# A change to a kernel

A Trainium2 kernel in raw Bass. Each change is traced through the code before it is run; then its result is given, and at the end why.

## The inputs

From the reference program:

~~~python
kernel_name = 'mk_adaln_d1_jaxref_r8_bc00a9'
~~~

The reference program's inputs, by name, type and shape:

~~~text
L0_attn_hidden_states: float32 [8, 512, 128]
L0_attn_Wq: float32 [128, 128]
L0_attn_bq: float32 [128]
L0_attn_Wk: float32 [128, 128]
L0_attn_bk: float32 [128]
L0_attn_Wv: float32 [128, 128]
L0_attn_bv: float32 [128]
L0_attn_Wo: float32 [128, 128]
L0_attn_bo: float32 [128]
L0_attn_rel_emb: float32 [257, 8]
L0_attn_M: float32 [16, 8, 8]
L0_attn_z: float32 [16, 8]
L0_attn_gate_alpha: float32 []
L0_ffn_gate_w: float32 [32, 128]
L0_ffn_gate_bias: float32 [32]
L0_ffn_w_gate: float32 [32, 64, 128]
L0_ffn_w_up: float32 [32, 64, 128]
L0_ffn_w_down: float32 [32, 128, 64]
L0_ffn_sh_gate: float32 [128, 128]
L0_ffn_sh_up: float32 [128, 128]
L0_ffn_sh_down: float32 [128, 128]
L0_c: float32 [8, 128]
L0_wmod: float32 [128, 768]
~~~

## The kernel

This version passes the check below. Parts that the changes do not touch are left out, as marked.

~~~python
from contextlib import ExitStack
import numpy as np
import concourse.bass as bass
from concourse import mybir
F32 = mybir.dt.float32
BF16 = mybir.dt.bfloat16
F32R = mybir.dt.float32r
ALU = mybir.AluOpType
ACT = mybir.ActivationFunctionType
AX_X = mybir.AxisListType.X
P = 128
B, S, D = 8, 512, 128
H, HD = 16, 8
HP = H // 2
KB = S // P
QG = 32
NG = S // QG
MAX_REL = 128
SLOT = 64
PIECES = [(0, 0), (0, 1), (0, 2), (1, 0), (1, 1), (2, 0)]
MROW = HD * len(PIECES)
TW = 2 * S
E, I, G = 32, 64, 8
TOPG, TOPK = 4, 8
BLK = E * I // P
BIG = 3.0e38
SCORE_SCALE = float(1.0 / np.sqrt(np.float32(HD)))
NT = 3
NPAIR = 2
SHARED = 2
TREES = 10
QL = 16
NL = S // QL
TAIL_BANK, OUT_BANK = 6, 3
MAX_BANK = (TAIL_BANK, 3)
UNIT = 8
NU = KB * NG // UNIT
QU = QG * UNIT
NGATED = 3
NINNER = 3
NSPREAD = 4
ONE = 1
VP = 9
PREP_LINKS, OUT_LINKS, ROUTE_LINKS = 18, 5, 17
PART_LINKS = (4, 3, 3, 2, 5, 0)
def tile_of(n):
    half, rest = divmod(n, KB * NG // 2)
    return rest // UNIT, half * UNIT + rest % UNIT
def near_columns(u):
    qb = u * QL // P
    return P * max(qb - 1, 0), P * min(qb + 2, KB)
def shared(b):
    return b < SHARED
def by_act(u):
    return u < 3 * TREES and u % 3 > 0
def pair_of(b, u):
    return 2 * (u % 3) if shared(b) else 2 * (u % NPAIR)
def near(kb, g):
    return abs(kb - g * QG // P) <= 1
def build(nc, a, out):
    ctx = ExitStack()
    with ctx:
        def sb(name, shape, dt=F32):
            return ctx.enter_context(nc.sbuf_tensor(name, shape, dt))
        def sem(name):
            return ctx.enter_context(nc.semaphore(name))
        ident = sb("ident", [P, P])
        identb = sb("identb", [P, P], BF16)
        wq, wk, wv, wo = (sb(n, [P, D]) for n in ("wq", "wk", "wv", "wo"))
        bq, bk = sb("bq", [P, 1]), sb("bk", [P, 1])
        bv, bo = sb("bv", [P, D]), sb("bo", [P, 1])
        mod_all = sb("mod_all", [P, 7, B])
        mod_mag = sb("mod_mag", [P, 2, B])
        mz = sb("mz", [P, D + H])
        gate, one_minus_gate = sb("gate", [P, 1]), sb("one_minus_gate", [P, 1])
        gate_in = sb("gate_in", [P, 1])
        minus_half = sb("minus_half", [P, KB])
        rel = sb("rel", [P, TW], BF16)
        rel_lead = sb("rel_lead", [P, TW], BF16)
        rel_far = sb("rel_far", [P, 2])
        own = sb("own", [P, HD])
        ownb = sb("ownb", [P, HD], BF16)
        piece_mask = sb("piece_mask", [P, 2])
        w_router = sb("w_router", [P, E])
        b_router = sb("b_router", [P, E])
        wg_hi, wg_lo, wu_hi, wu_lo = (
            sb(n, [P, BLK + 1, P], F32R) for n in ("wg_hi", "wg_lo", "wu_hi", "wu_lo"))
        wd = sb("wd", [P, BLK + 1, P])
        spread = sb("spread", [P, NSPREAD, S])
        x_pre = sb("x_pre", [P, KB, D])
        v_new = x_pre
        mod_pre = sb("mod_pre", [P, 2])
        stats = sb("stats", [P, KB, 6])
        mean_var = sb("mean_var", [P, KB, 2])
        rstd = sb("rstd", [P, KB])
        h_t = sb("h_t", [P, S])
        q_t, k_t = sb("q_t", [P, S]), sb("k_t", [P, S])
        rest = sb("rest", [P, S])
        q_pc, k_pc, far_pc = (sb(n, [P, 3, S], BF16) for n in ("q_pc", "k_pc", "far_pc"))
        q_even, q_odd = sb("q_even", [P, 3, S], BF16), sb("q_odd", [P, 3, S], BF16)
        q_lead = sb("q_lead", [P, HD, S // HD], BF16)
        sigma = sb("sigma", [P, S])
        linear = [sb(n, [P, KB, D]) for n in ("linear_even", "linear_odd")]
        linear_den = sb("linear_den", [P, KB, H])
        lead = sb("lead", [P, HP, S // HD], BF16)
        content_op = sb("content_op", [P, S // HD, HP, HD], BF16)
        rel_op = sb("rel_op", [P, S // HD, HP, HD], BF16)
        col_max = sb("col_max", [P, 2, 2, NL // 2], BF16)
        max_rows = sb("max_rows", [NL, 2, P], BF16)
        v_ones = sb("v_ones", [P, KB, VP * (H - 1) + 32])
        v_heads = v_ones[:, :, 0:VP * H].rearrange("p n (h m) -> p n h m", m=VP)
        kst = sb("kst", [P, HP, S], BF16)
        kst_far = sb("kst_far", [P, HP, S], BF16)
        qst = sb("qst", [P, 2, HP, S], BF16)
        qrel = sb("qrel", [P, H, S], BF16)
        probs = sb("probs", [P, 2, H, QU])
        spare = probs[:].rearrange("p a h q -> p (a h q)")
        ctx_t = spare[:, 0:4 * S].rearrange("p (a q) -> p a q", a=4)
        comb_t, attn_t, h2_t = ctx_t[:, 0, :], ctx_t[:, 1, :], ctx_t[:, 3, :]
        h2_nat = spare[:, 2 * S:3 * S].rearrange("p (n d) -> p n d", d=D)
        comb = spare[:, 4 * S:5 * S].rearrange("p (n d) -> p n d", d=D)
        x_res = spare[:, 5 * S:6 * S].rearrange("p (n d) -> p n d", d=D)
        gated = spare[:, 6 * S:9 * S].rearrange("p (a q) -> p a q", a=NGATED)
        silu_g = spare[:, 9 * S:11 * S].rearrange("p (a q) -> p a q", a=2)
        inner = spare[:, 11 * S:14 * S].rearrange("p (a q) -> p a q", a=NINNER)
        y_t = h_t[:]
        lead_copies = spread[:].rearrange("p a q -> p (a q)").bitcast(BF16).rearrange("p (g r k) -> p g r k", g=2, k=S)
        combine_t = sb("combine_t", [E, S])
        h2_hi, h2_lo = sb("h2_hi", [P, S], F32R), sb("h2_lo", [P, S], F32R)
        mod_post = sb("mod_post", [P, 5])
        den_inv = sb("den_inv", [P, KB * H])
        x1, x_keep = sb("x1", [P, KB, D]), sb("x_keep", [P, KB, D])
        mod_y = sb("mod_y", [P, 1])
        score = sb("score", [P, KB, E])
        biased = sb("biased", [P, KB, E])
        pair_hi, pair_lo = sb("pair_hi", [P, KB * G, 2]), sb("pair_lo", [P, KB * G, 2])
        top1, top2 = sb("top1", [P, KB * G]), sb("top2", [P, KB * G])
        low_hi, hi_lo = sb("low_hi", [P, KB * G]), sb("hi_lo", [P, KB * G])
        group_sum = sb("group_sum", [P, KB, G + 4])
        group_top = sb("group_top", [P, KB, 8])
        group_left = sb("group_left", [P, KB, G + 4])
        group_mask = sb("group_mask", [P, KB, G])
        masked = sb("masked", [P, KB, E])
        expert_top = sb("expert_top", [P, KB, 8])
        expert_left = sb("expert_left", [P, KB, E])
        chosen = masked
        weight = sb("weight", [P, KB, E])
        combine = weight
        weight_sum = sb("weight_sum", [P, KB])
        rel32 = spare[:, 0:TW]
        rel_lead32 = spare[:, TW:2 * TW]
        wmod = spare[:, 2 * TW:2 * TW + 6 * D]
        c_t = spare[:, 2 * TW + 6 * D:2 * TW + 6 * D + B]
        silu_c = spare[:, 2 * TW + 6 * D + B:2 * TW + 6 * D + 2 * B]
        rel_rest = rel_lead32
        rel_piece = wmod[:, 0:TW // 2].bitcast(BF16)
        stage = spread[:].rearrange("p a q -> p (a q)").rearrange("p (n i) -> p n i", i=P)
        last_gate, last_up = x_keep[:, 0, :], x_keep[:, 1, :]
        ps = ctx.enter_context(nc.psum_tensor("ps", [P, 8, 512], F32))
        bank = [ps[:, n, :] for n in range(8)]
        k_dram = nc.dram_tensor("k_rows", [2, len(PIECES), D, S], BF16, kind="Internal").ap()
        q_dram = nc.dram_tensor("q_rows", [3, len(PIECES), D, S], BF16, kind="Internal").ap()
        max_dram = nc.dram_tensor("max_rows_by_slot", [2, HP, S], BF16, kind="Internal").ap()
        combine_dram = nc.dram_tensor("combine_rows", [E, S], F32, kind="Internal").ap()
        lead_dram = nc.dram_tensor("q_lead_rows", [HD, D, S // HD], BF16, kind="Internal").ap()
        mod_in, experts_hi = sem("mod_in"), sem("experts_hi")
        first_in, tables_in, experts_in = sem("first_in"), sem("tables_in"), sem("experts_in")
        fills_in = sem("fills_in")
        experts_lo, up_in, max_copied, tree_chain = sem("experts_lo"), sem("up_in"), sem("max_copied"), sem("tree_chain")
        pool_set, vec_set, masks_ready, rel_lead_ready = (
            sem(n) for n in ("pool_set", "vec_set", "masks_ready", "rel_lead_ready"))
        consts_chain, consts_ready = sem("consts_chain"), sem("consts_ready")
        silu_c_done, gate_act, mod_mm = sem("silu_c_done"), sem("gate_act"), sem("mod_mm")
        lead_copied, lead_stored, max_stored = sem("lead_copied"), sem("lead_stored"), sem("max_stored")
        x_in, var_done, rstd_done, h_done, h_turned, h_t_done = (
            sem(n) for n in ("x_in", "var_done", "rstd_done", "h_done", "h_turned", "h_t_done"))
        q_mm, k_mm, v_mm, q_biased, k_biased, v_new_done = (
            sem(n) for n in ("q_mm", "k_mm", "v_mm", "q_biased", "k_biased", "v_new_done"))
        q_pieces_done, k_pieces_done, far_pieces_done, q_copies_done = (
            sem(n) for n in ("q_pieces_done", "k_pieces_done", "far_pieces_done", "q_copies_done"))
        copies_stored = sem("copies_stored")
        pieces_stored, lead_in, stacks_in = sem("pieces_stored"), sem("lead_in"), sem("stacks_in")
        neg_part_done, neg_exp_done, sigma_done, linear_mm, linear_halves = (
            sem(n) for n in ("neg_part_done", "neg_exp_done", "sigma_done", "linear_mm", "linear_halves"))
        prep_chain, out_chain, route_chain = sem("prep_chain"), sem("out_chain"), sem("route_chain")
        content_ready, rel_ready, scores_a, group_maxima, col_max_turned, max_rows_done, max_in = (
            sem(n) for n in ("content_ready", "rel_ready", "scores_a", "group_maxima", "col_max_turned", "max_rows_done", "max_in"))
        handed_over, scores_b, exps, pv_done = (sem(n) for n in ("handed_over", "scores_b", "exps", "pv_done"))
        res_in, ctx_copied_a, ctx_copied_v, ctx_turned = (
            sem(n) for n in ("res_in", "ctx_copied_a", "ctx_copied_v", "ctx_turned"))
        comb_done, comb_turned, comb_t_done, attn_mm, attn_t_done, attn_turned, residual_done = (
            sem(n) for n in ("comb_done", "comb_turned", "comb_t_done", "attn_mm", "attn_t_done", "attn_turned",
                             "residual_done"))
        var2_done, rstd2_done, h2_done, h2_turned, h2_t_done, h2_split = (
            sem(n) for n in ("var2_done", "rstd2_done", "h2_done", "h2_turned", "h2_t_done", "h2_split"))
        logits_done, sigmoid_done, combine_done, combine_turned, combine_t_done = (
            sem(n) for n in ("logits_done", "sigmoid_done", "combine_done", "combine_turned", "combine_t_done"))
        combine_stored = sem("combine_stored")
        spread_in = [sem(f"spread_in_{n}") for n in range(NSPREAD)]
        gate_mm, up_mm, silu_done, gated_done, inner_done, down_mm = (
            sem(n) for n in ("gate_mm", "up_mm", "silu_done", "gated_done", "inner_done", "down_mm"))
        y_t_done, y_turned, x2_done, stored = (sem(n) for n in ("y_t_done", "y_turned", "x2_done", "stored"))
        kept, h2_rounded = sem("kept"), sem("h2_rounded")
        carried = [h_done, x2_done, q_copies_done, stacks_in, content_ready, rel_ready, scores_b, pieces_stored, copies_stored, scores_a,
                   col_max_turned, max_in, exps, pv_done, comb_done, sigma_done, h_turned, far_pieces_done,
                   stored, linear_halves, linear_mm, handed_over, lead_copied, lead_stored,
                   max_stored, inner_done]
        mod_loads = [(c_t, a["c"]), (wmod, a["wmod"]), (bo[:], a["bo"])]
        first_loads = [
            (ident[:], a["ident"]), (wq[:], a["wq"]), (wk[:], a["wk"]),
            (wv[:], a["wv"]), (bq[:], a["bq"]), (bk[:], a["bk"]), (bv[:], a["bv"].partition_broadcast(P)),
            (gate_in[:], a["gate_alpha"].partition_broadcast(P)), (mz[:], a["mz"]), (rel_far[:], a["rel_far"]),
            (own[:], a["own"]),
        ]
        unused = [slice(SLOT * s + MROW, SLOT * (s + 1)) for s in range(2)]
        fills = []
        for s, rows in enumerate(unused):
            fills += [(qrel[rows, HP * t:HP * (t + 1), :].rearrange("p h q -> p (h q)").bitcast(F32),
                       a["zeros"][0:SLOT - MROW]) for t in range(2)]
            fills += [(dst[rows].rearrange("p a q -> p (a q)").bitcast(F32), a["ones"]) for dst in (kst, kst_far)]
        table_loads = [
            (rel_lead32, a["rel_lead"]), (rel32, a["rel"]), (piece_mask[:], a["piece_mask"]), (wo[:], a["wo"]),
            (w_router[:], a["w_router"]),
            (b_router[:], a["b_router"].partition_broadcast(P)),
        ]
        expert_loads = [(stage, a["wg"][:, 0:BLK, :]), (last_gate, a["wg"][:, BLK, :]), (last_up, a["wu"][:, BLK, :]),
                        (wd[:], a["wd"])]
        RUNS = [(0, 3, 0, 0), (3, 2, 1, 0), (5, 1, 2, 0)]
        N_STACK = 10
        N_STORES = 2 * len(RUNS)
        N_COPIES = 3 * len(RUNS)
        N_OPS = 4
        TURN_H, MM_Q, MM_K, MM_V, EXP_NEG, MM_LIN0, MM_LIN1 = 18, 21, 26, 34, 37, 50, 54
        PE_AT = dict(context=0, comb=5, attn=8, attn_turn=11, h2=20, route=23)
        ACT_AT = dict(comb=5, attn=8, h2=20, route=23)
        DVE_AT = dict(comb=2, hand=2, residual=11, norm=16, route=(25, 28, 31, 34, 37, 40))
        TURN_C = 58
        FIRST_AT = dict(comb=5, attn=11, attn_turn=17, residual=17, norm=23, h2=29, route=35)
        TURN_OUT = 2
        OUT_BLOCK, KEEP_BLOCK = 1, 6
        LEADS = [0] + [2] * 16
        LEAD_AT = [sum(LEADS[:k]) for k in range(len(LEADS) + 1)]
        if LEAD_AT[-1] != NL:
            raise ValueError(f"NL is {LEAD_AT[-1]}")
        TURN_AT = (9, len(LEADS))
        FIRST_BLOCK = 0
        SECOND_NORM = 5
        LEADS_FIRST = 2
        SLOTS = FIRST_BLOCK + BLK + 2
        VALUES = {3: (0, 1), 7: (2, 3)}
        POOL_SETS, VEC_SETS = 3, 4
        FIRST_MAXIMA = (8, 16)
        LINEAR_AT = 12
        TURN_EARLY = 20
        EXPERTS_AT = (11, 59)
        TABLE_AT = (17, 20, 23, 26)
        def at(b, steps, name):
            return steps[name] if b > 0 or name == "comb" else FIRST_AT[name]
        def max_bank(b, half):
            return 7 if b == 1 and half == 0 else MAX_BANK[half]
        block = ctx.enter_context(nc.Block())
        @block.sync
        def _(sp):
            def load(pairs, done):
                for dst, src in pairs:
                    sp.dma_start(dst, src).then_inc(done, 16)
            def load_x(b):
                sp.dma_start(x_pre[:], a["x"][bass.ds(b, 1)].rearrange("o (n p) d -> p (o n) d", p=P)
                             ).then_inc(x_in, 16)
            def load_for_output(b):
                sp.wait_ge(pv_done, ONE + 4 * NU * (b + 1))
                sp.nop(nofuse=True)
                sp.dma_start(x_res, a["x"][bass.ds(b, 1)].rearrange("o (n p) d -> p (o n) d", p=P)).then_inc(res_in, 16)
            def store_rows(to, pieces, of_keys, done):
                for r, n, pq, pk in RUNS:
                    rows = pieces[:, pk:pk + n, :] if of_keys else pieces[:, pq:pq + 1, :].broadcast_to([P, n, S])
                    sp.dma_start(to[r:r + n].rearrange("r p q -> p r q"), rows).then_inc(done, 16)
            def lead_trip(b):
                sp.wait_ge(lead_stored, ONE + 16 * (b + 1))
                sp.nop(nofuse=True)
                sp.wait_ge(rel_ready, ONE + N_OPS * b)
                sp.dma_start(lead[:].rearrange("p a j -> p (a j)"),
                             lead_dram.rearrange("i (r a) j -> r i (a j)", a=HP)).then_inc(lead_in, 16)
            def load_stack(s, to, source, half):
                sp.dma_start(to[SLOT * s:SLOT * s + MROW].rearrange("p a q -> p (a q)"),
                             source.rearrange("r (s d a) q -> s d r (a q)", s=2, d=HD)[half]).then_inc(stacks_in, 16)
            def store_pieces(b, first=False):
                sp.wait_ge(stacks_in, ONE + 16 * N_STACK * b)
                sp.nop(nofuse=True)
                sp.wait_ge(lead_copied, ONE + b + 1)
                sp.dma_start(lead_dram.rearrange("i p j -> p i j"), q_lead[:]).then_inc(lead_stored, 16)
                if first:
                    lead_trip(b)
                sp.wait_ge(q_pieces_done, b + 1)
                store_rows(q_dram[0], q_pc[:], False, pieces_stored)
                sp.wait_ge(k_pieces_done, b + 1)
                store_rows(k_dram[0], k_pc[:], True, pieces_stored)
                if not first:
                    lead_trip(b)
                else:
                    load(fills, fills_in)
                if first:
                    sp.wait_ge(pieces_stored, ONE + 16 * N_STORES)
                    sp.nop(nofuse=True)
                    sp.wait_ge(vec_set, VEC_SETS)
                    for s in range(2):
                        load_stack(s, qst[:, s], q_dram[0], s)
                        load_stack(s, kst[:], k_dram[0], s)
                sp.wait_ge(q_copies_done, ONE + 2 * b + 2)
                store_rows(q_dram[1], q_even[:], False, copies_stored)
                store_rows(q_dram[2], q_odd[:], False, copies_stored)
                sp.wait_ge(far_pieces_done, ONE + b + 1)
                store_rows(k_dram[1], far_pc[:], True, copies_stored)
            def load_stacks(b, fed=None, first=False):
                sp.wait_ge(pieces_stored, ONE + 16 * N_STORES * (b + 1))
                sp.nop(nofuse=True)
                sp.wait_ge(copies_stored, ONE + 16 * N_COPIES * (b + 1))
                sp.nop(nofuse=True)
                sp.wait_ge(scores_b, ONE + KB * NG * b)
                def spread_next(i):
                    if fed is not None:
                        load_spread(fed, NSPREAD + i)
                for s in range(2):
                    if not first:
                        load_stack(s, qst[:, s], q_dram[0], s)
                        spread_next(5 * s)
                        load_stack(s, kst[:], k_dram[0], s)
                        spread_next(5 * s + 1)
                    load_stack(s, kst_far[:], k_dram[1], s)
                    spread_next(5 * s + 2)
                    for t in range(2):
                        load_stack(s, qrel[:, HP * t:HP * (t + 1), :], q_dram[1 + s], t)
                        spread_next(5 * s + 3 + t)
                if fed is not None:
                    for n in range(NSPREAD + N_STACK, BLK):
                        load_spread(fed, n)
            def load_maxima(b, half):
                columns = slice(half * S // 2, (half + 1) * S // 2)
                sp.wait_ge(max_in, ONE + 32 * (2 * b + half))
                sp.nop(nofuse=True)
                sp.wait_ge(max_rows_done, 2 * b + half + 1)
                for s in range(2):
                    sp.dma_start(max_dram[s, :, columns].rearrange("a (u x) -> u a x", x=QL),
                                 max_rows[NL // 2 * s:NL // 2 * (s + 1), half, :].rearrange("u (a x) -> u a x", a=HP)
                                 ).then_inc(max_stored, 16)
                sp.wait_ge(max_stored, ONE + 32 * (2 * b + half + 1))
                sp.nop(nofuse=True)
                for s in range(2):
                    sp.dma_start(qst[SLOT * s + MROW:SLOT * s + MROW + 1, s, :, columns],
                                 max_dram[s:s + 1, :, columns]).then_inc(max_in, 16)
            def store_combine(f):
                sp.wait_ge(combine_t_done, f + 1)
                if f > 0:
                    sp.nop(nofuse=True)
                    sp.wait_ge(inner_done, ONE + BLK * f)
                sp.dma_start(combine_dram, combine_t[:]).then_inc(combine_stored, 16)
                sp.wait_ge(combine_stored, 16 * (f + 1))
            def load_spread(f, n):
                if BLK * f + n >= NSPREAD:
                    sp.wait_ge(inner_done, ONE + BLK * f + n - NSPREAD + 1)
                for e in range(2):
                    sp.dma_start(spread[I * e:I * (e + 1), n % NSPREAD, :],
                                 combine_dram[2 * n + e].partition_broadcast(I)).then_inc(spread_in[n % NSPREAD], 16)
            def store_out(b):
                sp.wait_ge(x2_done, ONE + b + 1)
                sp.nop(nofuse=True)
                sp.dma_start(out[bass.ds(b, 1)].rearrange("o (n p) d -> p (o n) d", p=P), x_keep[:]).then_inc(stored, 16)
            load(mod_loads, mod_in)
            load_x(0)
            load(first_loads, first_in)
            load(table_loads, tables_in)
            store_pieces(0, first=True)
            sp.wait_ge(fills_in, 16 * len(fills))
            sp.nop(nofuse=True)
            load_stacks(0, first=True)
            load_maxima(0, 0)
            load_maxima(0, 1)
            def first_spreads(f):
                store_combine(f)
                for n in range(NSPREAD):
                    load_spread(f, n)
            def one_batch(b, fed=None):
                sp.wait_ge(handed_over, ONE + b + 1)
                sp.nop(nofuse=True)
                load_x(b + 1)
                if b == 0:
                    load(expert_loads, experts_in)
                store_pieces(b + 1)
                if b == 0:
                    sp.wait_ge(experts_lo, 1)
                    load([(stage, a["wu"][:, 0:BLK, :])], up_in)
                if fed is not None:
                    first_spreads(fed)
                load_for_output(b)
                load_stacks(b + 1, fed)
                load_maxima(b + 1, 0)
                load_maxima(b + 1, 1)
            one_batch(0)
            for t in range(1, B - 1):
                one_batch(t, t - 1)
                store_out(t - 1)
            first_spreads(B - 2)
            load_for_output(B - 1)
            for n in range(NSPREAD, BLK):
                load_spread(B - 2, n)
            first_spreads(B - 1)
            store_out(B - 2)
            for n in range(NSPREAD, BLK):
                load_spread(B - 1, n)
            store_out(B - 1)
            sp.wait_ge(stored, ONE + 16 * B)
        @block.gpsimd
        def _(pool):
            for s in carried:
                pool.sem_inc(s, ONE)
            pool.memset(minus_half[:], -0.5).then_inc(pool_set, 1)
            pool.memset(q_even[:], 0.0).then_inc(pool_set, 1)
            pool.memset(q_odd[:], 0.0).then_inc(pool_set, 1)
            def first_norm(b):
                pool.wait_ge(var_done, b + 1)
                pool.tensor_tensor(rstd[:], mean_var[:, :, 1], minus_half[:], ALU.pow).then_inc(rstd_done, 1)
            def query_copies(b):
                pool.wait_ge(q_pieces_done, b + 1)
                pool.nop(nofuse=True)
                pool.wait_ge(copies_stored, ONE + 16 * N_COPIES * b)
                pool.nop(nofuse=True)
                for parity, dst in enumerate((q_even, q_odd)):
                    pool.tensor_copy(dst[:, :, parity:S:2], q_pc[:, :, parity:S:2]).then_inc(q_copies_done, 1)
            def content_operand(b, part):
                js = slice(part * S // HD // N_OPS, (part + 1) * S // HD // N_OPS)
                pool.tensor_tensor(content_op[:, js],
                                   q_pc[:, 0, :].rearrange("p (j i) -> p j i", i=HD)[:, js].unsqueeze(2).broadcast_to(
                                       [P, S // HD // N_OPS, HP, HD]),
                                   ownb[:].unsqueeze(1).unsqueeze(3).broadcast_to([P, S // HD // N_OPS, HP, HD]),
                                   ALU.mult).then_inc(content_ready, 1)
            def rel_operand(b, part):
                js = slice(part * S // HD // N_OPS, (part + 1) * S // HD // N_OPS)
                pool.tensor_tensor(rel_op[:, js],
                                   lead[:, :, js].rearrange("p a j -> p j a").unsqueeze(3).broadcast_to(
                                       [P, S // HD // N_OPS, HP, HD]),
                                   ownb[:].unsqueeze(1).unsqueeze(1).broadcast_to([P, S // HD // N_OPS, HP, HD]),
                                   ALU.mult).then_inc(rel_ready, 1)
            def weigh_block(f, n):
                pool.wait_ge(spread_in[n % NSPREAD], 32 * ((BLK * f + n) // NSPREAD + 1))
                pool.nop(nofuse=True)
                if n >= NINNER:
                    pool.wait_ge(down_mm, (BLK + 1) * f + n - NINNER + 1)
                    pool.nop(nofuse=True)
                pool.wait_ge(gated_done, (BLK + 1) * f + n + 1)
                pool.tensor_tensor(inner[:, n % NINNER, :], gated[:, n % NGATED, :], spread[:, n % NSPREAD, :],
                                   ALU.mult).then_inc(inner_done, 1)
            def second_norm(b):
                pool.wait_ge(var2_done, b + 1)
                pool.tensor_tensor(rstd[:], mean_var[:, :, 1], minus_half[:], ALU.pow).then_inc(rstd2_done, 1)
# ... lines 455 to 501 left out
        def _(act):
            act.wait_ge(mod_in, 16 * len(mod_loads))
            act.activation(silu_c, c_t, ACT.Silu).then_inc(silu_c_done, 1)
            act.wait_ge(first_in, 16 * len(first_loads))
            act.activation(gate[:], gate_in[:], ACT.Sigmoid).then_inc(gate_act, 1)
            def turned_h(b):
                act.wait_ge(h_turned, ONE + b + 1)
                act.activation(h_t[:], bank[3], ACT.Identity, bias=mod_pre[:, 0:1],
                               scale=mod_pre[:, 1:2]).then_inc(h_t_done, 1)
            def bias_q(b):
                act.wait_ge(sigma_done, ONE + b)
                act.wait_ge(q_mm, b + 1)
                act.activation(q_t[:], bank[3], ACT.Identity, bias=bq[:]).then_inc(q_biased, 1)
            def bias_k(b):
                act.wait_ge(far_pieces_done, ONE + b)
                act.wait_ge(k_mm, b + 1)
                act.activation(k_t[:], bank[3], ACT.Identity, bias=bk[:]).then_inc(k_biased, 1)
            def copy_lead(b):
                if b > 0:
                    act.wait_ge(q_pieces_done, b + 1)
                else:
                    act.wait_ge(prep_chain, 3)
                act.wait_ge(lead_stored, ONE + 16 * b)
                act.copy(q_lead[:], q_pc[:, 0, :].rearrange("p (j i) -> p i j", i=HD)).then_inc(lead_copied, 1)
            def lead_copy(b, u):
                group = TREES * b + u // 3
                if b == 1 and u == 1:
                    act.wait_ge(experts_lo, 2)
                if group >= 2:
                    act.wait_ge(group_maxima, NL * ((group - 2) // TREES) + 3 * ((group - 2) % TREES) + 4)
                act.wait_ge(scores_a, ONE + NL * b + u + 1)
                pair, row = pair_of(b, u), 2 * (u % 3 - 1)
                act.copy(lead_copies[:, (u // 3) % 2, row:row + 2, :], ps[:, pair:pair + 2, :]).then_inc(max_copied, 1)
            def exp_negative(b):
                act.wait_ge(neg_part_done, b + 1)
                act.activation(sigma[:], sigma[:], ACT.Exp).then_inc(neg_exp_done, 1)
            def copy_combine(b, at):
                if b > 0:
                    act.wait_ge(combine_stored, 16 * b)
                act.wait_ge(combine_turned, b + 1)
                act.copy(combine_t[:], bank[at][0:E, :]).then_inc(combine_t_done, 1)
            def attend(b, prepare_next):
                for n in range(KB * NG):
# ... lines 545 to 551 left out
                    if b == 0 and n == EXPERTS_AT[0]:
                        act.wait_ge(experts_in, 16 * len(expert_loads))
                        act.copy(wg_hi[:, BLK, :], last_gate)
                        act.copy(wu_hi[:, BLK, :], last_up)
# ... lines 556 to 570 left out
            def gate_block(f, n):
                act.wait_ge(gate_mm, (BLK + 1) * f + n + 1)
                if n >= 2:
                    act.wait_ge(gated_done, (BLK + 1) * f + n - 1)
                act.activation(silu_g[:, n % 2, :], bank[4], ACT.Silu).then_inc(silu_done, 1)
            def scale_output(f):
                act.wait_ge(kept, 2 * f + 1)
                act.wait_ge(down_mm, (BLK + 1) * (f + 1))
                act.activation(y_t, bank[7], ACT.Identity, scale=mod_y[:, 0:1]).then_inc(y_t_done, 1)
            def after_attend(b, feed, maxima_next):
# ... lines 581 to 583 left out
                def steps(h):
                    if h == at(b, ACT_AT, "comb"):
                        act.wait_ge(comb_turned, b + 1)
                        act.copy(comb_t, bank[TAIL_BANK]).then_inc(comb_t_done, 1)
# ... lines 588 to 591 left out
                    if h == at(b, ACT_AT, "h2"):
                        act.wait_ge(h2_turned, b + 1)
                        act.activation(h2_t, bank[TAIL_BANK], ACT.Identity, bias=mod_post[:, 1:2],
                                       scale=mod_post[:, 2:3]).then_inc(h2_t_done, 1)
                    if h == at(b, ACT_AT, "route"):
                        act.wait_ge(logits_done, b + 1)
                        act.activation(score[:], ps[:, TAIL_BANK, 0:KB * E].rearrange("p (n e) -> p n e", e=E),
                                       ACT.Sigmoid).then_inc(sigmoid_done, 1)
                for k in range(SLOTS):
# ... lines 601 to 603 left out
                    if feed and 0 <= n <= BLK:
                        gate_block(b - 1, n)
                    if maxima_next and shared(b + 1) and k < len(LEADS):
                        for u in range(LEAD_AT[k], LEAD_AT[k + 1]):
                            if by_act(u):
# ... lines 609 to 614 left out
            def feed_last(f):
                for n in range(BLK + 1):
                    gate_block(f, n)
                scale_output(f)
# ... lines 619 to 621 left out
            bias_k(0)
            act.wait_ge(tables_in, 16 * len(table_loads))
            act.copy(rel_lead[:], rel_lead32).then_inc(rel_lead_ready, 1)
            exp_negative(0)
# ... lines 626 to 637 left out
        def _(dve):
# ... lines 639 to 644 left out
            def const_link(ins):
                nonlocal consts
                consts += 1
                ins.then_inc(consts_chain, 1)
                dve.wait_ge(consts_chain, consts)
            def modulation():
                scales, gates = mod_all[:, 1:5:3, :], mod_all[:, 2:6:3, :]
                dve.wait_ge(mod_mm, 1)
                const_link(dve.tensor_copy(mod_all[:, 0:6, :], ps[:, 0, 0:6 * B].rearrange("p (m b) -> p m b", b=B)))
                const_link(dve.tensor_scalar(scales, scales, 1.0, None, ALU.add))
                const_link(dve.tensor_scalar(mod_mag[:], gates, -1.0, 0.25, ALU.mult, ALU.max))
                const_link(dve.tensor_tensor(mod_mag[:], mod_mag[:], gates, ALU.max))
                const_link(dve.tensor_scalar(gates, gates, 0.0, 2.0, ALU.is_ge, ALU.mult))
                const_link(dve.scalar_tensor_tensor(gates, gates, 1.0, mod_mag[:], ALU.subtract, ALU.mult))
                const_link(dve.tensor_scalar(mod_all[:, 6, :], mod_all[:, 2, :], bo[:], None, ALU.mult))
            def cut_table(step):
                if step == 0:
                    const_link(dve.tensor_copy(rel_piece, rel32))
                if step == 1:
                    const_link(dve.scalar_tensor_tensor(rel_rest, rel_piece, piece_mask[:, 0:1], rel32, ALU.mult, ALU.add))
                if step == 2:
                    const_link(dve.tensor_copy(rel_piece, rel_rest))
                if step == 3:
                    dve.scalar_tensor_tensor(rel[:], rel_piece, piece_mask[:, 1:2], rel_rest, ALU.mult,
                                             ALU.add).then_inc(consts_ready, 1)
            def variance(link, src, ready):
                for n in range(KB):
                    last = dve.bn_stats(stats[:, n, :], src[:, n, :])
                link(last)
                dve.nop(nofuse=True)
                for n in range(KB):
                    last = dve.bn_aggr(mean_var[:, n, :], stats[:, n, :])
                link(last)
                dve.tensor_scalar(mean_var[:, :, 1], mean_var[:, :, 1], 1e-5, None, ALU.add).then_inc(ready, 1)
            def normalise(src, to, done):
                for n in range(KB):
                    last = dve.tensor_scalar(to[:, n, :], src[:, n, :], mean_var[:, n, 0:1], rstd[:, n:n + 1],
                                             ALU.subtract, ALU.mult)
                last.then_inc(done, 1)
            def batch_columns(dst, first, count, b):
                dve.tensor_copy(dst[:], mod_all[:, first:first + count, bass.ds(b, 1)].rearrange("p m o -> p (m o)"))
            def prepare(b, first=False, route_of=None):
                count = 0
                def link(ins):
                    nonlocal count
                    count += 1
                    ins.then_inc(prep_chain, 1)
                    dve.wait_ge(prep_chain, PREP_LINKS * b + count)
# ... lines 693 to 700 left out
                if route_of is not None:
                    route(route_of)
                if first:
                    dve.wait_ge(first_in, 16 * len(first_loads))
                    dve.tensor_copy(ownb[:], own[:]).then_inc(masks_ready, 1)
                    dve.tensor_copy(identb[:], ident[:]).then_inc(masks_ready, 1)
# ... lines 707 to 709 left out
                def split(src, pc, done):
                    link(dve.tensor_copy(pc[:, 0, :], src[:]))
                    link(dve.tensor_tensor(rest[:], src[:], pc[:, 0, :], ALU.subtract))
                    link(dve.tensor_copy(pc[:, 1, :], rest[:]))
                    dve.tensor_tensor(pc[:, 2, :], rest[:], pc[:, 1, :], ALU.subtract).then_inc(done, 1)
# ... lines 715 to 758 left out
            def hand_over(b):
                dve.wait_ge(v_new_done, b + 1)
                dve.wait_ge(pv_done, ONE + 4 * NU * b)
                dve.tensor_copy(v_heads[:, :, :, 0:HD],
                                v_new[:].rearrange("p n (h d) -> p n h d", d=HD)).then_inc(handed_over, 1)
            def lead_maxima(b, u):
                if shared(b) and by_act(u):
                    return
                if u == 0:
                    dve.wait_ge(col_max_turned, ONE + 2 * b)
                dve.wait_ge(scores_a, ONE + NL * b + u + 1)
                pair = pair_of(b, u)
                dve.tensor_reduce(col_max[:, u // (NL // 2), :, u % (NL // 2)], ps[:, pair:pair + 2, :], AX_X,
                                  ALU.max).then_inc(group_maxima, 1)
                if shared(b) and 3 <= u <= 3 * TREES:
                    copied_maxima(b, u // 3 - 1)
# ... lines 775 to 788 left out
            def negate_maxima(b, half):
                if b > 0:
                    dve.wait_ge(max_stored, ONE + 32 * (2 * b + half - 1))
                dve.wait_ge(col_max_turned, ONE + 2 * b + half + 1)
                dve.tensor_scalar(max_rows[:, half, :].rearrange("r (a c i) -> r c a i", a=HP, c=2),
                                  bank[max_bank(b, half)].bitcast(BF16)[0:NL, 0:P].rearrange(
                                      "r (c a i) -> r c a i", a=HP, c=2),
                                  -1.0, None, ALU.mult).then_inc(max_rows_done, 1)
            def gate_block(f, n):
                e = (BLK + 1) * f + n
                dve.wait_ge(silu_done, e + 1)
                dve.wait_ge(up_mm, e + 1)
                if n >= NGATED:
                    dve.wait_ge(inner_done, ONE + BLK * f + n - NGATED + 1)
                dve.tensor_tensor(gated[:, n % NGATED, :], bank[5], silu_g[:, n % 2, :],
                                  ALU.mult).then_inc(gated_done, 1)
            def add_output(f):
                dve.wait_ge(kept, 2 * f + 2)
                dve.wait_ge(y_turned, f + 1)
                dve.tensor_tensor(x_keep[:], bank[OUT_BANK].rearrange("p (n d) -> p n d", d=D), x_keep[:],
                                  ALU.add).then_inc(x2_done, 1)
            def split(b, feed):
                dve.wait_ge(h2_t_done, b + 1)
                if feed:
                    dve.wait_ge(up_mm, (BLK + 1) * b)
                dve.tensor_copy(h2_hi[:], h2_t).then_inc(h2_rounded, 1)
                dve.wait_ge(h2_rounded, b + 1)
                dve.tensor_tensor(h2_lo[:], h2_t, h2_hi[:], ALU.subtract).then_inc(h2_split, 1)
            def keep(f):
                dve.wait_ge(stored, ONE + 16 * f)
                dve.tensor_copy(mod_y[:], mod_post[:, 3:4]).then_inc(kept, 1)
                dve.tensor_copy(x_keep[:], x1[:]).then_inc(kept, 1)
            def route(b, parts=range(6)):
                count = sum(PART_LINKS[:parts[0]])
                def link(ins):
                    nonlocal count
                    count += 1
                    ins.then_inc(route_chain, 1)
                    dve.wait_ge(route_chain, ROUTE_LINKS * b + count)
# ... lines 828 to 876 left out
            def after_attend(b, feed, maxima_next):
                count = 0
                def link(ins):
                    nonlocal count
                    count += 1
                    ins.then_inc(out_chain, 1)
                    dve.wait_ge(out_chain, OUT_LINKS * b + count)
                def combine_heads():
                    dve.wait_ge(linear_halves, ONE + 2 * (b + 1))
                    dve.wait_ge(ctx_turned, b + 1)
                    local = ps[:, 0:4, :].rearrange("p n (h m) -> p (n h) m", m=32)
                    link(dve.reciprocal(den_inv[:], local[:, :, HD]))
                    link(dve.tensor_scalar(den_inv[:], den_inv[:], gate[:], None, ALU.mult))
                    link(dve.tensor_tensor(comb.rearrange("p n (h d) -> p (n h) d", d=HD), local[:, :, 0:HD],
                                           den_inv[:].unsqueeze(2).broadcast_to([P, KB * H, HD]), ALU.mult))
                    dve.tensor_tensor(comb, comb, linear[b % 2][:], ALU.add).then_inc(comb_done, 1)
                def residual():
                    dve.wait_ge(res_in, 16 * (b + 1))
                    dve.wait_ge(attn_turned, b + 1)
                    dve.tensor_tensor(x1[:], bank[TAIL_BANK].rearrange("p (n d) -> p n d", d=D), x_res,
                                      ALU.add).then_inc(residual_done, 1)
                    dve.wait_ge(residual_done, b + 1)
                def steps(h):
                    if h == at(b, DVE_AT, "comb"):
                        combine_heads()
                    if maxima_next and h == DVE_AT["hand"]:
                        hand_over(b + 1)
                    if h == at(b, DVE_AT, "residual"):
                        residual()
                        variance(link, x1, var2_done)
                    if h == at(b, DVE_AT, "norm"):
                        dve.wait_ge(rstd2_done, b + 1)
                        normalise(x1, h2_nat, h2_done)
                    if not maxima_next and h in DVE_AT["route"]:
                        route(b, (DVE_AT["route"].index(h),))
                if feed:
                    dve.wait_ge(kept, 2 * b)
# ... lines 914 to 917 left out
                for k in range(SLOTS):
                    n = k - FIRST_BLOCK
                    steps(3 * k)
                    if k < LEADS_FIRST and feed and 0 <= n <= BLK:
                        gate_block(b - 1, n)
                    if maxima_next and k == TURN_AT[0] + 1 + shared(b + 1):
                        negate_maxima(b + 1, 0)
                    if maxima_next and k < len(LEADS):
                        for u in range(LEAD_AT[k], LEAD_AT[k + 1]):
                            lead_maxima(b + 1, u)
                    if maxima_next and k == TURN_AT[1]:
                        negate_maxima(b + 1, 1)
                    steps(3 * k + 1)
# ... lines 931 to 936 left out
            def feed_last(f):
                for n in range(BLK + 1):
                    gate_block(f, n)
                    if n == OUT_BLOCK:
                        add_output(f - 1)
                    if n == KEEP_BLOCK:
                        keep(f)
                add_output(f)
# ... lines 945 to 963 left out
            keep(B - 2)
            route(B - 2)
            after_attend(B - 1, True, False)
            feed_last(B - 1)
        @block.tensor
        def _(pe):
# ... lines 970 to 973 left out
            def turn(dst, src, identity):
                for n in range(KB):
                    last = pe.transpose(dst(n), src(n), identity)
                return last
            def cut(tile, n):
                return tile[:, P * n:P * (n + 1)]
            def turn_h(b):
                pe.wait_ge(h_done, ONE + b + 1)
                pe.nop(nofuse=True)
                pe.wait_ge(max_rows_done, 2 * b)
                turn(lambda n: cut(bank[3], n), lambda n: x_pre[:, n, :], ident[:]).then_inc(h_turned, 1)
            def project(b, w, before, done):
                pe.wait_ge(before, b + 1)
                pe.matmul(bank[3], w[:], h_t[:], start=True, stop=True).then_inc(done, 1)
            def project_v(b):
                if b > 0:
                    pe.wait_ge(k_biased, b + 1)
                for n in range(KB):
                    last = pe.matmul(cut(bank[3 if b > 0 else 7], n), cut(h_t, n), wv[:], start=True, stop=True)
                last.then_inc(v_mm, 1)
            def linear_half(b, half):
                if half == 0:
                    pe.wait_ge(sigma_done, ONE + b + 1)
                    pe.nop(nofuse=True)
                    pe.wait_ge(v_new_done, b + 1)
                elif b > 0:
                    pe.wait_ge(linear_halves, ONE + 2 * b + 1)
                for n in range(2):
                    last = pe.matmul(ps[:, 3 if b > 0 else 6 + half, (D + H) * n:(D + H) * (n + 1)], cut(sigma, 2 * half + n), mz[:],
                                     start=True, stop=True)
                last.then_inc(linear_mm, 1)
# ... lines 1005 to 1064 left out
            def turn_col_max(b, half):
                pe.wait_ge(group_maxima, NL * b + NL // 2 * (half + 1))
                pe.nop(nofuse=True)
                pe.transpose(bank[max_bank(b, half)].bitcast(BF16)[0:NL, 0:P],
                             col_max[:, half].rearrange("p s u -> p (s u)"), identb[:]).then_inc(col_max_turned, 1)
# ... lines 1070 to 1099 left out
            def turn_combine(b, at):
                pe.wait_ge(combine_done, b + 1)
                pe.nop(nofuse=True)
                turn(lambda n: bank[at][0:E, P * n:P * (n + 1)], lambda n: combine[:, n, :],
                     ident[:]).then_inc(combine_turned, 1)
# ... lines 1105 to 1135 left out
            def two_part_product(dst, w_hi, w_lo):
                pe.matmul(dst, w_lo, h2_hi[:], start=True, stop=False)
                pe.matmul(dst, w_hi, h2_lo[:], start=False, stop=False)
                return pe.matmul(dst, w_hi, h2_hi[:], start=False, stop=True)
            def gate_block(f, n):
                if n >= 1:
                    pe.wait_ge(silu_done, (BLK + 1) * f + n)
                else:
                    pe.wait_ge(h2_split, f + 1)
                two_part_product(bank[4], wg_hi[:, n, :], wg_lo[:, n, :]).then_inc(gate_mm, 1)
            def up_block(f, n):
                if n >= 1:
                    pe.wait_ge(gated_done, (BLK + 1) * f + n)
                two_part_product(bank[5], wu_hi[:, n, :], wu_lo[:, n, :]).then_inc(up_mm, 1)
            def down_block(f, n):
                if n < BLK:
                    pe.wait_ge(inner_done, ONE + BLK * f + n + 1)
                    src = inner[:, n % NINNER, :]
                else:
                    pe.wait_ge(gated_done, (BLK + 1) * (f + 1))
                    src = gated[:, n % NGATED, :]
                pe.matmul(bank[7], wd[:, n, :], src, start=(n == 0), stop=(n == BLK)).then_inc(down_mm, 1)
            def turn_output(f):
                pe.wait_ge(y_t_done, f + 1)
                turn(lambda n: cut(bank[OUT_BANK], n), lambda n: cut(y_t, n), ident[:]).then_inc(y_turned, 1)
            def after_attend(b, feed, maxima_next):
                def steps(h):
                    if h == PE_AT["context"]:
# ... lines 1164 to 1174 left out
                        last.then_inc(ctx_turned, 1)
                    if h == at(b, PE_AT, "comb"):
                        pe.wait_ge(comb_done, ONE + b + 1)
                        turn(lambda n: cut(bank[TAIL_BANK], n), lambda n: comb[:, n, :], ident[:]).then_inc(comb_turned, 1)
                    if h == at(b, PE_AT, "attn"):
                        pe.wait_ge(comb_t_done, b + 1)
# ... lines 1181 to 1184 left out
                    if h == at(b, PE_AT, "h2"):
                        pe.wait_ge(h2_done, b + 1)
                        turn(lambda n: cut(bank[TAIL_BANK], n), lambda n: h2_nat[:, n, :], ident[:]).then_inc(h2_turned, 1)
                    if h == at(b, PE_AT, "route"):
                        pe.wait_ge(h2_t_done, b + 1)
                        for n in range(KB):
# ... lines 1191 to 1193 left out
                def leads_of(k):
                    us = range(LEAD_AT[k], LEAD_AT[k + 1]) if maxima_next and k < len(LEADS) else range(0)
                    if feed:
                        lead_scores(b + 1, us)
                    else:
                        for u in us:
                            lead_scores(b + 1, [u])
                for k in range(SLOTS):
# ... lines 1202 to 1221 left out
                    steps(3 * k + 2)
                    if maxima_next and k == TURN_AT[0] + shared(b + 1):
                        if b > 0:
                            pe.wait_ge(sigmoid_done, b + 1)
                        turn_col_max(b + 1, 0)
                    if maxima_next and k == TURN_AT[1]:
                        turn_col_max(b + 1, 1)
                if feed:
# ... lines 1230 to 1233 left out
            def feed_last(f):
                for n in range(BLK + 1):
                    gate_block(f, n)
                    up_block(f, n)
                    if n == OUT_BLOCK:
                        turn_output(f - 1)
                    if n >= 2:
                        down_block(f, n - 2)
                down_block(f, BLK - 1)
                down_block(f, BLK)
                turn_output(f)
            pe.wait_ge(first_in, 16 * len(first_loads))
            turn_h(0)
            project(0, wq, h_t_done, q_mm)
# ... lines 1248 to 1263 left out
            pe.wait_ge(vec_set, VEC_SETS)
            pe.wait_ge(tables_in, 16 * len(table_loads))
            attend(0, True)
            after_attend(0, False, True)
            pe.wait_ge(experts_lo, 2)
            pe.wait_ge(experts_in, 16 * len(expert_loads))
            for t in range(1, B - 1):
                attend(t, True, t - 1)
# ... lines 1272 to 1275 left out
def _layouts(v):
# ... lines 1277 to 1283 left out
    for r, (_, pk) in enumerate(PIECES):
        rel[:, r:MROW:len(PIECES)] = table.transpose(0, 2, 1)
        for left_out in range(pk):
            piece_mask[:, r:MROW:len(PIECES), left_out] = -1.0
    rel_lead = np.asarray(v["L0_attn_rel_emb"])[
        np.clip(np.arange(HD)[:, None] - (np.arange(TW) - (S - 1))[None, :], -MAX_REL, MAX_REL) + MAX_REL]
    rel_far = np.stack([np.tile(np.repeat(np.asarray(v["L0_attn_rel_emb"])[r], HP), 2) for r in (2 * MAX_REL, 0)], 1)
# ... lines 1291 to 1295 left out
    def inner_weights(routed, shared):
        w = np.concatenate([np.asarray(routed).reshape(E * I, D), np.asarray(shared)], 0)
        return np.ascontiguousarray(w.T).reshape(D, BLK + 1, P)
    down = np.asarray(v["L0_ffn_w_down"]).transpose(0, 2, 1).reshape(BLK, P, D)
    down = np.concatenate([down, t(v["L0_ffn_sh_down"])[None]], 0).transpose(1, 0, 2)
    return {
        "x": np.asarray(v["L0_attn_hidden_states"]), "c": t(v["L0_c"]),
        "rel_lead": np.tile(np.ascontiguousarray(rel_lead.transpose(2, 0, 1)).reshape(SLOT, TW), (2, 1)), "rel_far": rel_far,
        "own": np.tile(np.eye(HD, dtype=f), (H, 1)),
# ... lines 1305 to 1318 left out
def kernel(**inputs):
# ... lines 1320 to 1323 left out
    for name, value in _layouts(inputs).items():
        value = np.ascontiguousarray(value)
        arrays[f"in_{name}"] = value
        aps[name] = nc.dram_tensor(f"in_{name}", value.shape, mybir.dt.from_np(value.dtype),
                                   kind="ExternalInput").ap()
    out = nc.dram_tensor("out", (B, S, D), F32, kind="ExternalOutput").ap()
# ... lines 1330 to 1333 left out
~~~

## The check

Each version is built for the chip and then run in the instruction-level simulator with its race detector on. The run must end, and the outputs must be finite and agree with the reference within bounds. A version can fail by a data race, a semaphore race, a deadlock, NaN or inf, wrong values, a read of memory that it has not written, or a refusal by the build. The simulator fills memory that was never written with NaN and refuses most reads of bytes that still belong to an earlier tile.

## Change 1, to the kernel above

~~~diff
--- before.py
+++ after.py
@@ -233,16 +233,16 @@
         TURN_H, MM_Q, MM_K, MM_V, EXP_NEG, MM_LIN0, MM_LIN1 = 18, 21, 26, 34, 37, 50, 54
         PE_AT = dict(context=0, comb=5, attn=8, attn_turn=11, h2=20, route=23)
         ACT_AT = dict(comb=5, attn=8, h2=20, route=23)
-        DVE_AT = dict(comb=2, hand=2, residual=11, norm=16, route=(25, 28, 31, 34, 37, 40))
+        DVE_AT = dict(comb=2, hand=26, residual=11, norm=16, route=(25, 28, 31, 34, 37, 40))
         TURN_C = 58
         FIRST_AT = dict(comb=5, attn=11, attn_turn=17, residual=17, norm=23, h2=29, route=35)
         TURN_OUT = 2
         OUT_BLOCK, KEEP_BLOCK = 1, 6
-        LEADS = [0] + [2] * 16
+        LEADS = [0, 1] + [2] * 15 + [1]
         LEAD_AT = [sum(LEADS[:k]) for k in range(len(LEADS) + 1)]
         if LEAD_AT[-1] != NL:
             raise ValueError(f"NL is {LEAD_AT[-1]}")
-        TURN_AT = (9, len(LEADS))
+        TURN_AT = (10, len(LEADS) - 1)
         FIRST_BLOCK = 0
         SECOND_NORM = 5
         LEADS_FIRST = 2
~~~

### Trace

1. The hunks.
   - `hand` goes from 2 to 26. This moves `hand_over(b + 1)` on the Vector queue (`v_heads`, `v_new`, semaphore `handed_over`).
   - `LEADS` becomes `[0, 1] + [2] * 15 + [1]`. This changes which slot handles each `u`, touching `ps` pairs, `col_max`, `lead_copies`, `scores_a`, `group_maxima` and `max_copied`.
   - `TURN_AT` becomes `(10, len(LEADS) - 1)`. This touches both column-maxima turns and negations, banks 6, 7 and 3, `col_max_turned` and `max_rows_done`.

2. Counts. NL = 512/16 = 32 and BLK = 2048/128 = 16, so SLOTS = 18.
   - The new list has 18 entries with sum 0+1+30+1 = 32, so the `raise` is not taken.
   - `LEAD_AT` is 0, 0, 1, 3, ..., 29, 31, 32. Slot 1 has u=0, slot 2 has 1 and 2, slot 9 has 15 and 16, slot 16 has 29 and 30, slot 17 has 31.
   - Slot 17 exists in `range(SLOTS)` and passes `k < len(LEADS)`. `TURN_AT` = (10, 17), so its second entry is numerically unchanged.

3. Is `hand_over` still reached? 26 = 3·8 + 2, and the old 2 = 3·0 + 2 is the same residue, shared by `comb=2` and `residual=11`. The Vector call for that residue sits in left-out lines, but `comb=2` needs it. It is therefore called once, in slot 8.

4. Does a queue wait on `handed_over` in a way that closes a cycle? `one_batch(b + 1)` on SP starts with `sp.wait_ge(handed_over, ONE + b + 2)`.
   - Before that, `one_batch(b)` ends with `load_maxima(b + 1, 1)`, which needs `max_rows_done` from Vector slot 17. SP was already held past slot 8.
   - The SP work needed during `after_attend(b)`, including `load_for_output(b)` and the spreads, comes after a wait on the previous hand-over only. No cycle appears here.

5. Can the later write of `v_heads` meet a reader? Old readers are closed by `pv_done >= ONE + 4 * NU * (b + 1)`. New readers are in `attend(b + 1)`, whose `values` body is left out. After this hand-over `x_pre` is next overwritten by `load_x`, after the `handed_over` wait. Slot 8 also precedes both negations (slot 11 or 12, and 17), so anything chained through `max_rows_done` and `max_in` still follows it in Vector queue position.

6. First half, unshared batch. The Tensor engine turns at k=10, after that slot's leads, waiting `group_maxima` NL·b+16.
   - Vector gives the sixteenth in slot 9 (u=15), and negates at k=11 before the slot's leads. Vector stops there with the first 16 maxima already posted, so the turn can run.
   - Bank 6 is used by h2 at 20 and route at 23. The turn comes after h=32 and behind `sigmoid_done >= b + 1`.

7. First half, batch 1 (shared, no feed). The turn is at k=11 and the negation at k=12, in bank 7.
   - The count after u=3m is 1+3m, which agrees with ScalarE's `3 * (...) + 4`. At u=15 it is 16, made of six direct groups and ten copied ones, exactly u=0..15. That is slot 9.
   - The first-batch tail in bank 6 runs to route 35, but the turn uses bank 7, so they do not meet.

8. Shared leads across three queues. Slot 2: PE writes u=1, 2 into pairs 2 and 4, and ScalarE copies both after `experts_lo >= 2`.
   - Slot 3: Vector reduces u=3, then takes `copied_maxima(1, 0)`, whose copies ScalarE made in slot 2.
   - Slot 16: u=29 is copied by ScalarE and u=30 makes Vector combine group 9. PE supplies both in that slot, and 29's copy does not depend on 30's reduction. Slot 17: u=31 goes to Vector, pair 2. The count is 32.

9. Is `lead_scores` sound for `range(1, 3)` or a single u? Its body is left out. For an unshared batch u=2 reuses u=0's pair, reduced in slot 1, so even taking both waits at the start is satisfiable. Slot 3 with 3, 4 needs 1, 2 from slot 2.

10. Second half. In slot 17 Vector does u=31 and then `negate_maxima(b + 1, 1)`. The PE turn stands after `steps(3 * k + 2)`, waiting for all 32 maxima, so bank 3 (u=31's second bank) is read before it is overwritten. Where PE calls `leads_of(17)` is left out, but the turn ends the slot.
   - Feed blocks stop at n=16 in slot 16, so the last Vector gating is already issued. PE's remaining down products wait on Pool and Vector work that precedes u=31.

11. Ends. `after_attend(B - 1, True, False)` skips hand, leads and turns. The `max_stored` and `col_max_turned` thresholds count events, not slots, so they are unchanged.

12. Forecast: no fault found. The riskiest access is the PE turn into bank 3 in the same slot as lead 31. It is closed by `pe.wait_ge(group_maxima, NL * b + NL // 2 * (half + 1))`. The residual risk is in the unseen `lead_scores` and slot body. A pass is expected.

Verdict before the run: it passes the check (chance of passing: 85 in 100).

### Result

The version passed the check.

## Why change 1 passed

A near version deadlocked:

~~~text
DeadlockException: Deadlock detected!
simulate(): machine quiescent with 14 timeline(s) still parked — deadlock:
  Core 0: DVE waits for SP, SP waits for DVE.
  Core 0: DVE is stuck at I-4274 (BNStats, kernel.py:672): x_in (Sem122) is 32 and must be >= 48. SP I-220 (DMACopy, kernel.py:268) would add 16, but comes 6 instructions after I-212, where SP is stuck; 5 more instructions would add to it.
  Core 0: SP is stuck at I-212 (DMACopy, kernel.py:343): max_rows_done (Sem155) is 3 and must be >= 4. DVE I-4526 (TensorScalarPtr, kernel.py:793) would add 1
~~~

From that version to this one:

~~~diff
--- before.py
+++ after.py
@@ -243,5 +243,5 @@
         if LEAD_AT[-1] != NL:
             raise ValueError(f"NL is {LEAD_AT[-1]}")
-        TURN_AT = (10, len(LEADS))
+        TURN_AT = (10, len(LEADS) - 1)
         FIRST_BLOCK = 0
         SECOND_NORM = 5
~~~

The easiest place to break is the second column-maxima turn. `LEADS` grows from 17 to 18 entries, while `SLOTS = FIRST_BLOCK + BLK + 2` stays at 18, so `for k in range(SLOTS)` ends at k = 17. Both `turn_col_max(b + 1, 1)` and `negate_maxima(b + 1, 1)` run only when `k == TURN_AT[1]`. With `len(LEADS) - 1` that is 17, the slot of the last lead, u = 31. The Vector queue reduces it before negating, and the Tensor queue waits for all 32 `group_maxima`.

The near version keeps `len(LEADS)`, which is now 18, a slot that never comes. Batch 0 gives two `max_rows_done` and the first half of batch 1 gives the third. `load_maxima(1, 1)` needs 2·1 + 1 + 1 = 4, and SP stops at I-212 with 3. The third `load_x` lies behind it in `one_batch(1)`, so Vector stops at I-4274 with `x_in` at 32 of 48. I-4526 stands behind that stop; it is likely a negation of the next batch.

The deciding rule is the code's: an event keyed to a slot needs a slot inside the loop. In the kernel before the change, `len(LEADS)` was itself 17.

The trace in hindsight. The forecast was right. Step 2 decided it: it recounts 18 entries, `TURN_AT` = (10, 17) and "Slot 17 exists in `range(SLOTS)`"; step 10 adds the order within that slot. It did not say that an unadjusted `len(LEADS)` would be 18 and skip the turn, which the near run shows. Step 3 rested on a left-out Vector call of `steps`; steps 7, 8 and 9 on the left-out bodies of `copied_maxima` and `lead_scores`; step 10 on unseen Tensor lines of the slot. The pass shows that the later `hand_over` and the new lead split hold in the simulator; it settles nothing about a chip.

To carry over. When a schedule list is lengthened and an event's slot is derived from its length, recompute that slot and check that the loop reaches it, then that its inputs are produced in or before that slot.
